# A change to a kernel

A Trainium2 kernel in Tile for eight cores. Each change is traced through the code before it is run; then its result is given, and at the end why.

## The inputs

From the reference program:

~~~python
kernel_name = 'mk_cond_resid_d2_seqx_r8_35dda5'
~~~

The reference program's inputs, by name, type and shape, before any split over the cores:

~~~text
x: bfloat16 [128, 32, 128]
cond_1024: bfloat16 [128, 128]
L0_cond_gate_w: bfloat16 [384, 4]
L0_cond_gate_b: bfloat16 [4]
L0_cond_time_w: bfloat16 [128, 8]
L0_cond_time_b: bfloat16 [8]
L0_cond_ew1: bfloat16 [4, 128, 512]
L0_cond_eb1: bfloat16 [4, 512]
L0_cond_ew2: bfloat16 [4, 512, 128]
L0_cond_eb2: bfloat16 [4, 128]
L0_cond_sw1: bfloat16 [128, 512]
L0_cond_sb1: bfloat16 [512]
L0_cond_sw2: bfloat16 [512, 128]
L0_cond_sb2: bfloat16 [128]
L1_cond_router_W: bfloat16 [256, 8]
L1_cond_router_bias: bfloat16 [8]
L1_cond_w1: bfloat16 [128, 256]
L1_cond_w3: bfloat16 [128, 256]
L1_cond_w2: bfloat16 [256, 128]
L1_cond_W1e: bfloat16 [8, 128, 128]
L1_cond_W2e: bfloat16 [8, 128, 128]
~~~

## The kernel

This version passes the check below.

~~~python
import numpy as np
import ml_dtypes
import concourse.bass as bass
from concourse import mybir
from concourse.replica_groups import get_cc_xor_peer_info
BF = mybir.dt.bfloat16
F32 = mybir.dt.float32
AF = mybir.ActivationFunctionType
OP = mybir.AluOpType
AX = mybir.AxisListType
EI = mybir.EngineType
def input_shard_spec():
    ax = ("core_a", "core_b", "hbm")
    return {"x": (ax, None, None), "cond_1024": (ax, None)}
def _consts():
    P = np.arange(128)
    q, b = P // 16, P % 16
    ident6 = 6.0 * np.eye(128)
    sel = np.zeros((128, 4, 3, 16))
    for j in range(4):
        l = q * 4 + j
        head, wrist = l < 10, (l >= 10) & (l < 20)
        sel[P, j, 0, b] = 1.0
        sel[P, j, 1, b] = ~wrist
        sel[P, j, 2, b] = ~head
    tie = np.tile(np.arange(8) * 2.0**-22, (128, 1))
    return np.concatenate([ident6, sel.reshape(128, 192), tie], axis=1).astype(ml_dtypes.bfloat16)
RNG = {
    0: [(0, 512)], 3: [(0, 512)], 4: [(0, 512)],
    1: [(0, 96), (160, 320), (416, 512)],
    2: [(96, 256), (320, 512)],
}
CUT = {
    0: [(0, 256), (256, 512)],
    1: [(0, 96), (160, 256), (256, 320), (416, 512)],
    2: [(96, 256), (320, 512)],
}
ORDER = [0, 3, 1, 2, 4]
def kernel(tc, ins, outs):
    nc = tc.nc
    out = outs[0]
    g = {k.replace("L0_cond_", "a_").replace("L1_cond_", "b_"): v for k, v in ins.items()}
    cdram = nc.inline_tensor(_consts(), name="kconsts")
    with (
        tc.sbuf_pool(name="w", bufs=1) as wp,
        tc.sbuf_pool(name="s", bufs=1) as sp,
        tc.sbuf_pool(name="hb", bufs=2) as hp,
        tc.sbuf_pool(name="he", bufs=4) as hep,
        tc.psum_pool(name="ph", bufs=3) as ph,
        tc.psum_pool(name="py", bufs=3) as py,
        tc.psum_pool(name="pa", bufs=1) as pa,
        tc.psum_pool(name="pm", bufs=1) as pm,
        tc.manual_schedule(engines={EI.PE, EI.Activation, EI.SP, EI.DVE}),
    ):
        x_tok = sp.tile([128, 4, 128], BF, name="x_tok")
        nc.sync.dma_start(out=x_tok[:].rearrange("p j d -> p (j d)"), in_=g["x"].rearrange("b (q j) d -> q b (j d)", j=4))
        ew1 = [wp.tile([128, 512], BF, name=f"ew1_{e}") for e in range(5)]
        ew2 = [wp.tile([128, 4, 128], BF, name=f"ew2_{e}") for e in range(5)]
        def ld1(eng, e):
            eng.dma_start(out=ew1[e][:], in_=g["a_ew1"][e, :, :] if e < 4 else g["a_sw1"][:, :])
        def ld2(eng, e):
            s = g["a_ew2"][e, :, :] if e < 4 else g["a_sw2"][:, :]
            eng.dma_start(out=ew2[e][:].rearrange("p c d -> p (c d)"), in_=s.rearrange("(p c) d -> p (c d)", c=4))
        cst = wp.tile([128, 328], BF, name="cst")
        ident6 = cst[:, 0:128]
        tie = cst[:, 320:328]
        sel = cst[:, 128:320].rearrange("p (j s) -> p j s", j=4)
        b1h = sp.tile([128, 5, 4], BF, name="b1h")
        b2h = sp.tile([128, 5], BF, name="b2h")
        tc_tok = sp.tile([16, 128], BF, name="tc_tok")
        gw = sp.tile([128, 3, 4], BF, name="gw")
        tw = sp.tile([128, 8], BF, name="tw")
        rw = sp.tile([128, 2, 8], BF, name="rw")
        brow = sp.tile([1, 12], BF, name="brow")
        rb = sp.tile([128, 8], BF, name="rb")
        w1 = wp.tile([128, 256], BF, name="w1")
        w3 = wp.tile([128, 256], BF, name="w3")
        w2 = wp.tile([128, 2, 128], BF, name="w2")
        we1 = wp.tile([128, 8, 128], BF, name="we1")
        we2 = wp.tile([128, 8, 128], BF, name="we2")
        ident = sp.tile([128, 128], BF, name="ident")
        nc.gpsimd.memset(ident[:], 1.0)
        nc.gpsimd.affine_select(out=ident[:], in_=ident[:], compare_op=OP.is_equal, fill=0.0, base=0,
                                pattern=[[-1, 128]], channel_multiplier=1)
        with nc.allow_non_contiguous_dma(reason="small vectors"):
            ld1(nc.scalar, 0)
            nc.sync.dma_start(out=b1h[:, 0:4, :], in_=g["a_eb1"].rearrange("e (p c) -> p e c", c=4))
            ld2(nc.sync, 0)
            nc.sync.dma_start(out=cst[:], in_=cdram[:, :])
            nc.sync.dma_start(out=gw[:], in_=g["a_gate_w"].rearrange("(k d) e -> d k e", k=3))
            ld1(nc.sync, 3)
            nc.sync.dma_start(out=tc_tok[:], in_=g["cond_1024"][:, :])
            ld2(nc.sync, 3)
            for e in (1, 2, 4):
                ld1(nc.sync, e)
                ld2(nc.sync, e)
            nc.sync.dma_start(out=b1h[:, 4, :], in_=g["a_sb1"].rearrange("(p c) -> p c", c=4))
            nc.gpsimd.dma_start(out=tw[:], in_=g["a_time_w"][:, :])
            nc.gpsimd.dma_start(out=brow[:, 0:4], in_=g["a_gate_b"][None, :])
            nc.gpsimd.dma_start(out=brow[:, 4:12], in_=g["a_time_b"][None, :])
            nc.gpsimd.dma_start(out=b2h[:, 0:4], in_=g["a_eb2"].rearrange("e d -> d e"))
            nc.gpsimd.dma_start(out=b2h[:, 4:5], in_=g["a_sb2"][:, None])
            nc.gpsimd.dma_start(out=rw[:], in_=g["b_router_W"].rearrange("(k d) e -> d k e", k=2))
            nc.gpsimd.dma_start(out=rb[:], in_=g["b_router_bias"][None, :].broadcast_to([128, 8]))
            nc.sync.dma_start(out=w1[:], in_=g["b_w1"][:, :])
            nc.sync.dma_start(out=w3[:], in_=g["b_w3"][:, :])
            nc.sync.dma_start(out=we1[:], in_=g["b_W1e"].rearrange("e c h -> c e h"))
            nc.sync.dma_start(out=w2[:].rearrange("p c d -> p (c d)"), in_=g["b_w2"].rearrange("(p c) d -> p (c d)", c=2))
            nc.sync.dma_start(out=we2[:], in_=g["b_W2e"].rearrange("e h c -> h e c"))
        zt = sp.tile([128, 512], BF, name="zt")
        nc.vector.memset(zt[:], 0.0)
        warm = sp.tile([128, 1], F32, name="warm")
        nc.vector.memset(warm[:], 0.0)
        warm2 = sp.tile([128, 1], F32, name="warm2")
        nc.scalar.activation(out=warm2[:], in_=warm[:], func=AF.Gelu_apprx_tanh)
        ebase = sp.tile([16, 4], F32, name="ebase")
        nc.vector.memset(ebase[:], float(np.float32(np.e)))
        zz = sp.tile([16, 8], F32, name="zz")
        nc.vector.memset(zz[:, 4:8], -3e38)
        ones32 = sp.tile([16, 128], F32, name="ones32")
        nc.vector.memset(ones32[:], 1.0)
        pw = ph.tile([128, 512], F32, name="pw", tag="h")
        for n in (512, 512, 512, 512, 192):
            nc.tensor.matmul(pw[:, 0:n], lhsT=zt[:, 0:128], rhs=zt[:, 0:n], start=True, stop=True)
        pt = [ph.tile([128, 2, 8, 16], BF, name="pt", tag="h") for _ in range(2)]
        for j in range(4):
            nc.tensor.transpose(pt[j // 2][:, j % 2, :, :].rearrange("d q b -> d (q b)"), x_tok[:, j, :], ident[:])
        xT = sp.tile([128, 2, 8, 2, 16], BF, name="xT")
        nc.vector.tensor_copy(out=xT[:, 0].rearrange("d q j b -> d j q b"), in_=pt[0][:])
        nc.scalar.copy(out=xT[:, 1].rearrange("d q j b -> d j q b"), in_=pt[1][:])
        xTf = xT[:].rearrange("d h q j b -> d (h q j b)")
        pw2 = ph.tile([128, 512], F32, name="pw2", tag="h")
        nc.tensor.matmul(pw2[:, 0:384], lhsT=zt[:, 0:128], rhs=zt[:, 0:384], start=True, stop=True)
        b1 = sp.tile([128, 5, 4], F32, name="b1")
        nc.vector.tensor_copy(out=b1[:, 0:4, :], in_=b1h[:, 0:4, :])
        b2 = sp.tile([128, 5], F32, name="b2")
        gw32 = sp.tile([128, 3, 4], F32, name="gw32")
        tw32 = sp.tile([128, 8], F32, name="tw32")
        brow32 = sp.tile([1, 12], F32, name="brow32")
        U = [(e, c) for e in ORDER[:4] for c in range(4)] + [(4, u) for u in range(4)]
        NU = len(U)
        pst, hst, yst = {}, {}, {}
        def w1_mm(k):
            e, c = U[k]
            p = ph.tile([128, 512], F32, name="p_h", tag="h")
            pst[k] = p
            if e == 4:
                h, cp = c // 2, c % 2
                for s in range(2):
                    nc.tensor.matmul(p[:, 256 * s:256 * s + 256], lhsT=ew1[4][:, 2 * cp + s::4], rhs=xTf[:, 256 * h:256 * h + 256], start=(s == 0), stop=True, skip_group_check=True)
                return
            o = 0
            for a_, b_ in ([(0, 256), (256, 512)] if k == 0 else RNG[e]):
                nc.tensor.matmul(p[:, o:o + b_ - a_], lhsT=ew1[e][:, c::4], rhs=xTf[:, a_:b_], start=(o == 0), stop=True, skip_group_check=True)
                o += b_ - a_
        def width(e):
            return sum(b_ - a_ for a_, b_ in RNG[e])
        def gelu0(k, s=None):
            e, c = U[k]
            p = pst[k]
            if e not in hst:
                hst[e] = hp.tile([128, 4, 512], BF, name="h", tag="h")
            if e == 4:
                h, cp = c // 2, c % 2
                for s_ in range(2) if s is None else [s]:
                    nc.scalar.activation(out=hst[4][:, 2 * cp + s_, 256 * h:256 * h + 256], in_=p[:, 256 * s_:256 * s_ + 256], func=AF.Gelu_apprx_tanh, bias=b1[:, 4, 2 * cp + s_:2 * cp + s_ + 1])
                return
            n = width(e)
            nc.scalar.activation(out=hst[e][:, c, 0:n], in_=p[:, 0:n], func=AF.Gelu_apprx_tanh, bias=b1[:, e, c:c + 1])
        def w2_mm(k):
            e, c = U[k]
            if e == 4:
                h, cp = c // 2, c % 2
                for s in range(2):
                    cc_ = 2 * cp + s
                    mm(acc_at(256 * h, 256 * h + 256), ew2[4][:, cc_, :], hst[4][:, cc_, 256 * h:256 * h + 256], start=(cc_ == 0), stop=(cc_ == 3))
                return
            if c == 0:
                yst[e] = py.tile([128, 512], F32, name="p_y", tag="y")
            n = width(e)
            nc.tensor.matmul(yst[e][:, 0:n], lhsT=ew2[e][:, c, :], rhs=hst[e][:, c, 0:n], start=(c == 0), stop=(c == 3), skip_group_check=True)
        acc = {}
        def acc_at(a_, b_):
            h = a_ // 256
            if h not in acc:
                acc[h] = (py if h else pa).tile([128, 256], F32, name="acc", tag="y" if h else "a")
            return acc[h][:, a_ - 256 * h:b_ - 256 * h]
        misc = pm.tile([128, 512], F32, name="misc", tag="m")
        pagg, ptc, plg, pgb = misc[:, 0:48], misc[:, 48:64], misc[0:16, 64:76], misc[:, 128:192]
        prt = misc[:, 192:224].rearrange("p (j e) -> p j e", j=4)
        def mm(out, lhsT, rhs, start=False, stop=True):
            nc.tensor.matmul(out, lhsT=lhsT, rhs=rhs, start=start, stop=stop, skip_group_check=True)
        w1_mm(0)
        w1_mm(1)
        for j in range(4):
            mm(pagg, x_tok[:, j, :], sel[:, j, :], start=(j == 0))
        gelu0(0)
        w1_mm(2)
        mm(ptc, tc_tok[:], ident[0:16, 0:16])
        w2_mm(0)
        agg = sp.tile([128, 48], F32, name="agg")
        nc.vector.tensor_scalar(out=agg[:, 0:16], in0=pagg[:, 0:16], scalar1=1.0 / 32, scalar2=None, op0=OP.mult)
        nc.vector.tensor_scalar(out=agg[:, 16:48], in0=pagg[:, 16:48], scalar1=1.0 / 22, scalar2=None, op0=OP.mult)
        nc.vector.tensor_scalar(out=tw32[:], in0=tw[:], scalar1=0.5, scalar2=None, op0=OP.mult)
        nc.vector.tensor_copy(out=gw32[:], in_=gw[:])
        gelu0(1)
        w1_mm(3)
        w2_mm(1)
        th = sp.tile([128, 16], F32, name="th")
        nc.scalar.activation(out=th[:], in_=ptc, func=AF.Tanh, scale=0.5)
        gelu0(2)
        si = sp.tile([128, 16], F32, name="si")
        nc.vector.scalar_tensor_tensor(out=si[:], in0=th[:], scalar=1.0, in1=ptc, op0=OP.add, op1=OP.mult)
        nc.vector.tensor_copy(out=brow32[:, 0:8], in_=brow[:, 0:8])
        nc.vector.tensor_tensor(out=brow32[:, 8:12], in0=brow[:, 8:12], in1=tie[0:1, 0:4], op=OP.subtract)
        w1_mm(4)
        mm(plg[:, 0:12], ones32[0:1, 0:16], brow32[:, 0:12])
        mm(plg[:, 4:12], si[:], tw32[:])
        for k in range(3):
            mm(plg[:, 0:4], agg[:, 16 * k:16 * k + 16], gw32[:, k, :])
        tcr = sp.tile([128, 16, 8], BF, name="tcr")
        nc.vector.tensor_copy(out=tcr[:], in_=ptc.unsqueeze(2).broadcast_to([128, 16, 8]))
        w2_mm(2)
        gelu0(3)
        w1_mm(5)
        w2_mm(3)
        lg = sp.tile([16, 4], F32, name="lg")
        nc.vector.tensor_copy(out=lg[:], in_=plg[:, 0:4])
        z = zz[:, 0:4]
        nc.vector.scalar_tensor_tensor(out=z, in0=plg[:, 4:8], scalar=1.0, in1=lg[:], op0=OP.add, op1=OP.mult)
        nc.vector.tensor_tensor(out=z, in0=z, in1=plg[:, 8:12], op=OP.add)
        m8 = sp.tile([16, 8], F32, name="m8")
        nc.vector.max(out=m8[:], in_=zz[:])
        zs = sp.tile([16, 4], F32, name="zs")
        nc.vector.tensor_scalar(out=zs[:], in0=z, scalar1=m8[:, 0:1], scalar2=None, op0=OP.subtract)
        E4 = sp.tile([16, 4], F32, name="E4")
        nc.gpsimd.tensor_tensor(out=E4[:], in0=ebase[:], in1=zs[:], op=OP.pow)
        nc.vector.tensor_copy(out=b2[:], in_=b2h[:])
        nc.vector.tensor_copy(out=b1[:, 4, :], in_=b1h[:, 4, :])
        xJ = sp.tile([128, 4, 16, 8], BF, name="xJ")
        for h in range(2):
            nc.gpsimd.tensor_copy(out=xJ[:, 2 * h:2 * h + 2].rearrange("d j b q -> d j q b"), in_=xT[:, h].rearrange("d q j b -> d j q b"))
        we = sp.tile([16, 4], F32, name="we")
        ss = sp.tile([16, 2], F32, name="ss")
        nc.vector.scalar_tensor_tensor(out=we[:], in0=z, scalar=m8[:, 1:2], in1=E4[:], op0=OP.is_ge, op1=OP.mult, accum_out=ss[:, 0:1])
        nc.vector.tensor_reduce(out=ss[:, 1:2], in_=E4[:], axis=AX.X, op=OP.add)
        dn = sp.tile([16, 1], F32, name="dn")
        nc.vector.scalar_tensor_tensor(out=dn[:], in0=ss[:, 1:2], scalar=1e-8, in1=ss[:, 0:1], op0=OP.mult, op1=OP.add)
        nc.vector.reciprocal(out=dn[:], in_=dn[:])
        W4 = sp.tile([16, 4, 16], F32, name="W4")
        nc.vector.scalar_tensor_tensor(out=W4[:], in0=we[:].unsqueeze(2).broadcast_to([16, 4, 16]), scalar=dn[:],
                                       in1=ident[0:16, 0:16].unsqueeze(1).broadcast_to([16, 4, 16]), op0=OP.mult, op1=OP.mult)
        gbc = sp.tile([128, 4, 16], F32, name="gbc")
        rbp = sp.tile([128, 8], F32, name="rbp")
        tg = {}
        def gate(e):
            n = width(e)
            tg[e] = hep.tile([128, 512], BF, name="tg", tag="tg")
            nc.vector.scalar_tensor_tensor(
                out=tg[e][:, 0:n].rearrange("p (l b) -> p l b", b=16), in0=yst[e][:, 0:n].rearrange("p (l b) -> p l b", b=16),
                scalar=b2[:, e:e + 1], in1=gbc[:, e, :].unsqueeze(1).broadcast_to([128, n // 16, 16]), op0=OP.add, op1=OP.mult)
        def add_gated(e, h):
            o = 0
            for a_, b_ in CUT[e]:
                if a_ // 256 == h:
                    mm(acc_at(a_, b_), ident[:], tg[e][:, o:o + b_ - a_], stop=False)
                o += b_ - a_
        lo = sp.tile([128, 2, 2, 16, 8], BF, name="lo")
        x1 = sp.tile([128, 2, 2, 16, 8], BF, name="x1")
        x1f = x1[:].rearrange("d h j b q -> d (h j b q)")
        lof = lo[:].rearrange("d h j b q -> d (h j b q)")
        def half(t, h):
            return t[h][:].rearrange("d (q j b) -> d q j b", q=8, j=2)
        def make_x1(h):
            nc.vector.tensor_scalar(out=lo[:, h].rearrange("d j b q -> d q j b"), in0=half(acc, h), scalar1=b2[:, 4:5], scalar2=None, op0=OP.add)
            nc.vector.tensor_tensor(out=x1f[:, 256 * h:256 * h + 256], in0=lof[:, 256 * h:256 * h + 256],
                                    in1=xJ[:].rearrange("d j b q -> d (j b q)")[:, 256 * h:256 * h + 256], op=OP.add)
        p13, u1s, v = {}, {}, {}
        def sh_w(h, which, pool, tag):
            p = pool.tile([128, 2, 256], F32, name="p_sh", tag=tag)
            w = (w1, w3)[which]
            for c in range(2):
                mm(p[:, c, :], w[:, c::2], x1f[:, 256 * h:256 * h + 256], start=(c == 0))
            p13.setdefault(h, []).append(p)
        def sh_tanh(h):
            u1s[h] = hp.tile([128, 2, 256], F32, name="u1", tag="u1")
            nc.scalar.activation(out=u1s[h][:], in_=p13[h][0][:], func=AF.Tanh, scale=0.5)
        def sh_p3(h):
            p13[h].append(hp.tile([128, 2, 256], BF, name="p3s", tag="p3s"))
            nc.scalar.copy(out=p13[h][2][:], in_=p13[h][1][:])
        def sh_a(h):
            v[h] = hp.tile([128, 2, 256], BF, name="v1", tag="v1")
            nc.vector.scalar_tensor_tensor(out=v[h][:], in0=u1s[h][:], scalar=1.0, in1=p13[h][0][:], op0=OP.add, op1=OP.mult)
        def sh_v(h):
            eng = nc.gpsimd if len(p13[h]) == 3 else nc.vector
            eng.tensor_tensor(out=v[h][:], in0=v[h][:], in1=p13[h][-1][:], op=OP.mult)
        def sh_mul(h):
            sh_a(h)
            sh_v(h)
        def rt_mm(h):
            for j in (2 * h, 2 * h + 1):
                mm(prt[:, j, :], lof[:, 128 * j:128 * j + 128], rw[:, 0, :])
        R = [128, 4, 8]
        u4, u2, S, wt, qt, s2, ms, mc, mx = [sp.tile(R, F32, name=n) for n in ("u4", "u2", "S", "wt", "qt", "s2", "ms", "mc", "mx")]
        den, rr, cb = [sp.tile([128, 4], F32, name=n) for n in ("den", "rr", "cb")]
        comb = sp.tile(R, BF, name="comb")
        def per_tok(t):
            return t[:].unsqueeze(2).broadcast_to(R)
        def rt_tanh():
            nc.scalar.activation(out=u4[:], in_=prt, func=AF.Tanh, scale=0.25)
            nc.scalar.activation(out=u2[:], in_=prt, func=AF.Tanh, scale=0.5)
        def rt_a():
            nc.gpsimd.tensor_tensor(out=qt[:], in0=u4[:], in1=u4[:], op=OP.mult)
            nc.gpsimd.tensor_scalar(out=qt[:], in0=qt[:], scalar1=1.0, scalar2=None, op0=OP.add)
            nc.vector.tensor_scalar(out=wt[:], in0=u4[:], scalar1=1.0, scalar2=None, op0=OP.add)
            nc.vector.scalar_tensor_tensor(out=S[:], in0=u2[:], scalar=0.5, in1=rbp[:].unsqueeze(1).broadcast_to(R), op0=OP.mult, op1=OP.add)
            nc.vector.tensor_tensor(out=wt[:], in0=wt[:], in1=wt[:], op=OP.mult)
            for j in range(4):
                nc.vector.max(out=mx[:, j, :], in_=S[:, j, :])
            nc.vector.reciprocal(out=qt[:], in_=qt[:])
            nc.vector.tensor_tensor(out=mc[:], in0=S[:], in1=mx[:, :, 1:2].broadcast_to(R), op=OP.is_ge)
            nc.vector.tensor_tensor(out=s2[:], in0=wt[:], in1=qt[:], op=OP.mult)
            nc.vector.tensor_tensor(out=ms[:], in0=mc[:], in1=s2[:], op=OP.mult)
        def rt_b():
            nc.vector.tensor_reduce(out=den[:], in_=ms[:], axis=AX.X, op=OP.add)
            nc.vector.tensor_scalar(out=rr[:], in0=den[:], scalar1=0.5, scalar2=1e-9, op0=OP.mult, op1=OP.add)
            nc.vector.tensor_scalar(out=cb[:], in0=den[:], scalar1=2e-9, scalar2=None, op0=OP.is_le)
            nc.vector.reciprocal(out=rr[:], in_=rr[:])
            nc.vector.tensor_tensor(out=mc[:], in0=mc[:], in1=per_tok(cb), op=OP.mult)
            nc.vector.tensor_tensor(out=ms[:], in0=ms[:], in1=per_tok(rr), op=OP.mult)
            nc.vector.tensor_tensor(out=comb[:], in0=ms[:], in1=mc[:], op=OP.max)
        gelu0(4)
        w1_mm(6)
        w2_mm(4)
        for k in range(5, 16):
            gelu0(k)
            w1_mm(k + 2)
            if k == 10:
                mm(pgb, ones32[:], W4[:].rearrange("p e b -> p (e b)"))
                nc.vector.tensor_copy(out=gbc[:].rearrange("p e b -> p (e b)"), in_=pgb)
                gate(0)
            w2_mm(k)
            if k == 10:
                nc.vector.scalar_tensor_tensor(out=rbp[:], in0=rb[:], scalar=0.5, in1=tie, op0=OP.add, op1=OP.subtract)
                gate(3)
            if k == 11:
                mm(prt, tcr[:].rearrange("p b q -> p (b q)"), rw[:, 1, :].unsqueeze(1).broadcast_to([128, 4, 8]))
                for j in range(4):
                    mm(prt[:, j, :], xJ[:, j].rearrange("d b q -> d (b q)"), rw[:, 0, :])
            if k == 12:
                gate(1)
                nc.gpsimd.tensor_tensor(out=tg[0][:], in0=tg[0][:], in1=tg[3][:], op=OP.add)
            if k == 15:
                gate(2)
        gelu0(16)
        w1_mm(18)
        w2_mm(16)
        gelu0(17)
        for h in range(2):
            if h:
                w1_mm(19)
                gelu0(18)
                w2_mm(18)
            for e in (1, 2, 0):
                add_gated(e, h)
            if h:
                rt_mm(0)
                sh_w(0, 0, py, "y")
                sh_w(0, 1, py, "y")
                gelu0(19)
                w2_mm(19)
            else:
                w2_mm(17)
            make_x1(h)
        warm4 = sp.tile([128, 1], F32, name="warm4")
        nc.scalar.activation(out=warm4[:], in_=hst[4][:, 3, 511:512], func=AF.Gelu)
        hes, bcs = {}, {}
        oacc = [pa.tile([128, 2, 128], F32, name="oaccA", tag="a"), None]
        def e_w(h, i):
            p = ph.tile([128, 2, 256], F32, name="p_e", tag="h")
            for s in range(2):
                mm(p[:, s, :], we1[:, 2 * i + s, :], x1f[:, 256 * h:256 * h + 256], start=(s == 0))
            hes[h, i] = p
        def e_g(h, i):
            p = hes[h, i]
            he = sp.tile([128, 2, 256], BF, name=f"he{h}{i}")
            nc.scalar.activation(out=he[:], in_=p[:], func=AF.Gelu)
            hes[h, i] = he
        def accum(h, t, rhs, first=False, last=False):
            for j in range(2):
                mm(oacc[h][:, j, :], t[:, 128 * j:128 * j + 128], rhs, start=(first and j == 0), stop=(last and j == 1))
        def bc_mm(h, i, pool=py, tag="y"):
            bc = pool.tile([128, 2, 256], BF, name="bc", tag=tag)
            for s in range(2):
                for j in range(2):
                    nc.tensor.transpose(bc[:, s, 128 * j:128 * j + 128], comb[:, 2 * h + j, 2 * i + s:2 * i + s + 1].broadcast_to([128, 128]), ident[:])
            bcs[h, i] = bc
        def gmul(h, i):
            hg = hep.tile([128, 2, 256], BF, name="hg", tag="hg")
            nc.vector.tensor_tensor(out=hg[:], in0=hes.pop((h, i))[:], in1=bcs[h, i][:], op=OP.mult)
            bcs[h, i] = hg
        def e_acc(h, i):
            hg = bcs.pop((h, i))
            for s in range(2):
                accum(h, hg[:, s, :], we2[:, 2 * i + s, :], last=(i == 3 and s == 1))
        def res_acc(h):
            accum(h, x1f[:, 256 * h:256 * h + 256], ident6, first=True)
        def sh_acc(h):
            for c in range(2):
                accum(h, v[h][:, c, :], w2[:, c, :])
        osb = sp.tile([128, 2, 256], BF, name="osb")
        def evac(h):
            nc.scalar.mul(out=osb[:, h, :], in_=oacc[h][:].rearrange("p j d -> p (j d)"), mul=1.0 / 6)
        def keep_warm(h, n):
            for _ in range(n):
                mm(oacc[h][:].rearrange("p j d -> p (j d)"), zt[:, 0:128], zt[:, 0:256])
        e_w(0, 0)
        e_w(0, 1)
        rt_mm(1)
        rt_tanh()
        e_g(0, 0)
        rt_a()
        rt_b()
        e_w(0, 2)
        res_acc(0)
        sh_tanh(0)
        e_g(0, 1)
        sh_p3(0)
        sh_mul(0)
        sh_w(1, 0, pm, "m")
        keep_warm(0, 3)
        sh_w(1, 1, ph, "h")
        e_g(0, 2)
        sh_tanh(1)
        e_w(0, 3)
        e_g(0, 3)
        e_w(1, 0)
        sh_p3(1)
        e_g(1, 0)
        bc_mm(0, 0)
        gmul(0, 0)
        bc_mm(0, 1)
        gmul(0, 1)
        sh_mul(1)
        e_w(1, 1)
        e_g(1, 1)
        e_acc(0, 0)
        bc_mm(0, 2)
        gmul(0, 2)
        e_acc(0, 1)
        e_w(1, 2)
        e_g(1, 2)
        bc_mm(0, 3)
        gmul(0, 3)
        sh_acc(0)
        e_acc(0, 2)
        e_w(1, 3)
        e_g(1, 3)
        bc_mm(1, 0)
        gmul(1, 0)
        oacc[1] = pm.tile([128, 2, 128], F32, name="oaccB", tag="m")
        res_acc(1)
        bc_mm(1, 1)
        gmul(1, 1)
        e_acc(0, 3)
        evac(0)
        e_acc(1, 0)
        bc_mm(1, 2)
        gmul(1, 2)
        sh_acc(1)
        e_acc(1, 1)
        bc_mm(1, 3)
        gmul(1, 3)
        e_acc(1, 2)
        e_acc(1, 3)
        evac(1)
        every = sp.tile([128, 2, 7, 256], BF, name="every")
        odst = out.rearrange("(r b) (q j) d -> r b q (j d)", r=8, j=4)
        def dst(a_, b_, fs):
            return odst[a_:b_, :, :, fs].rearrange("r b q f -> (b q) r f")
        tot = [sum(bin(get_cc_xor_peer_info(r, r).peer_dma_mask).count("1") for r in rs) for rs in ((1, 2, 3), (4, 5, 6, 7))]
        with tc.collective(replica_groups=[list(range(8))], shared_outs=[every[:]], sems=4) as cc:
            for arm in tc.SwitchCoreId(engines=[EI.Pool, EI.SP], n=128):
                rank = arm.logical % 8
                if rank:
                    peer = get_cc_xor_peer_info(arm.logical, rank, node_id_4=arm.node_id_4)
                    for h in range(2):
                        cc.remote_dma(every[:, h, rank - 1, :], osb[:, h, :], remote_sem=cc.sems[2 * h + (rank > 3)], pid=peer.peer_pid,
                                      routing_id=peer.peer_routing_id, dma_engine_mask=peer.peer_dma_mask)
                else:
                    cc.wait_entry_barrier(synchronizes=[every[:]])
                    for h in range(2):
                        fs = slice(256 * h, 256 * h + 256)
                        nc.sync.dma_start(out=dst(0, 1, fs), in_=osb[:, h:h + 1, :])
                        for n, (a_, b_) in enumerate(((1, 4), (4, 8))):
                            cc.wait_inc(cc.sems[2 * h + n], tot[n], acquire=[every[:, h, a_ - 1:b_ - 1, :]])
                            nc.sync.dma_start(out=dst(a_, b_, fs), in_=every[:, h, a_ - 1:b_ - 1, :])
~~~

## The check

Each version is built for the chip and then run in the instruction-level simulator with its race detector on. The run must end, and the outputs must be finite and agree with the reference within bounds. A version can fail by a data race, a semaphore race, a deadlock, NaN or inf, wrong values, a read of memory that it has not written, or a refusal by the build. The simulator fills memory that was never written with NaN and refuses most reads of bytes that still belong to an earlier tile. Tile gives a tile its slot at its first write; tiles of one tag take their slots in the order in which the code first writes them, while other ready work may be reordered; a deadlock over slots is found when the kernel is built. The race detector takes semaphore waits and drains, with what follows from them, as order. Queue order serves between TensorE's matmuls and transposes, except in the row-tile case below; on another engine it does not order a compute instruction's write after an earlier compute instruction's read, whatever the distance. It also counts as data races, when nothing orders them, two engines on one PSUM bank and 32-partition quadrant, reads included; two matmuls from different row tiles of one tiling mode into one bank and quadrant; and two Pool instructions in which different Q7 cores both read or both write the same 16 partitions, the cores being counted from each operand's start partition. A wait on an engine's compute instruction covers its earlier compute instructions. Most reads of SBUF or PSUM bytes last written under another tensor's name are refused, padding included.

## Change 1, to the kernel above

~~~diff
--- before.py
+++ after.py
@@ -117,6 +117,9 @@
         nc.vector.memset(ebase[:], float(np.float32(np.e)))
         zz = sp.tile([16, 8], F32, name="zz")
         nc.vector.memset(zz[:, 4:8], -3e38)
+        pm1 = sp.tile([1, 32], BF, name="pm1")
+        nc.vector.memset(pm1[:, 0:16], 1.0)
+        nc.vector.memset(pm1[:, 16:32], -1.0)
         ones32 = sp.tile([16, 128], F32, name="ones32")
         nc.vector.memset(ones32[:], 1.0)
         pw = ph.tile([128, 512], F32, name="pw", tag="h")
@@ -131,12 +134,13 @@
         xTf = xT[:].rearrange("d h q j b -> d (h q j b)")
         pw2 = ph.tile([128, 512], F32, name="pw2", tag="h")
         nc.tensor.matmul(pw2[:, 0:384], lhsT=zt[:, 0:128], rhs=zt[:, 0:384], start=True, stop=True)
+        xJ = sp.tile([128, 4, 16, 8], BF, name="xJ")
+        nc.gpsimd.tensor_copy(out=xJ[:, 0:2].rearrange("d j b q -> d j q b"), in_=xT[:, 0].rearrange("d q j b -> d j q b"))
         b1 = sp.tile([128, 5, 4], F32, name="b1")
         nc.vector.tensor_copy(out=b1[:, 0:4, :], in_=b1h[:, 0:4, :])
         b2 = sp.tile([128, 5], F32, name="b2")
         gw32 = sp.tile([128, 3, 4], F32, name="gw32")
         tw32 = sp.tile([128, 8], F32, name="tw32")
-        brow32 = sp.tile([1, 12], F32, name="brow32")
         U = [(e, c) for e in ORDER[:4] for c in range(4)] + [(4, u) for u in range(4)]
         NU = len(U)
         pst, hst, yst = {}, {}, {}
@@ -186,7 +190,8 @@
                 acc[h] = (py if h else pa).tile([128, 256], F32, name="acc", tag="y" if h else "a")
             return acc[h][:, a_ - 256 * h:b_ - 256 * h]
         misc = pm.tile([128, 512], F32, name="misc", tag="m")
-        pagg, ptc, plg, pgb = misc[:, 0:48], misc[:, 48:64], misc[0:16, 64:76], misc[:, 128:192]
+        pagg, plg, pgb = misc[:, 0:48], misc[0:16, 64:76], misc[:, 128:192]
+        ptc = py.tile([128, 16], F32, name="ptc", tag="y")[:]
         prt = misc[:, 192:224].rearrange("p (j e) -> p j e", j=4)
         def mm(out, lhsT, rhs, start=False, stop=True):
             nc.tensor.matmul(out, lhsT=lhsT, rhs=rhs, start=start, stop=stop, skip_group_check=True)
@@ -196,7 +201,7 @@
             mm(pagg, x_tok[:, j, :], sel[:, j, :], start=(j == 0))
         gelu0(0)
         w1_mm(2)
-        mm(ptc, tc_tok[:], ident[0:16, 0:16])
+        mm(ptc, tc_tok[:], ident[0:16, 0:16], start=True)
         w2_mm(0)
         agg = sp.tile([128, 48], F32, name="agg")
         nc.vector.tensor_scalar(out=agg[:, 0:16], in0=pagg[:, 0:16], scalar1=1.0 / 32, scalar2=None, op0=OP.mult)
@@ -211,15 +216,12 @@
         gelu0(2)
         si = sp.tile([128, 16], F32, name="si")
         nc.vector.scalar_tensor_tensor(out=si[:], in0=th[:], scalar=1.0, in1=ptc, op0=OP.add, op1=OP.mult)
-        nc.vector.tensor_copy(out=brow32[:, 0:8], in_=brow[:, 0:8])
-        nc.vector.tensor_tensor(out=brow32[:, 8:12], in0=brow[:, 8:12], in1=tie[0:1, 0:4], op=OP.subtract)
         w1_mm(4)
-        mm(plg[:, 0:12], ones32[0:1, 0:16], brow32[:, 0:12])
+        mm(plg[:, 0:12], pm1[:, 0:16], brow[:, 0:12])
+        mm(plg[:, 8:12], pm1[:, 16:32], tie[0:1, 0:4])
         mm(plg[:, 4:12], si[:], tw32[:])
         for k in range(3):
             mm(plg[:, 0:4], agg[:, 16 * k:16 * k + 16], gw32[:, k, :])
-        tcr = sp.tile([128, 16, 8], BF, name="tcr")
-        nc.vector.tensor_copy(out=tcr[:], in_=ptc.unsqueeze(2).broadcast_to([128, 16, 8]))
         w2_mm(2)
         gelu0(3)
         w1_mm(5)
@@ -235,11 +237,11 @@
         nc.vector.tensor_scalar(out=zs[:], in0=z, scalar1=m8[:, 0:1], scalar2=None, op0=OP.subtract)
         E4 = sp.tile([16, 4], F32, name="E4")
         nc.gpsimd.tensor_tensor(out=E4[:], in0=ebase[:], in1=zs[:], op=OP.pow)
+        tcr = sp.tile([128, 16, 8], BF, name="tcr")
+        nc.vector.tensor_copy(out=tcr[:], in_=ptc.unsqueeze(2).broadcast_to([128, 16, 8]))
         nc.vector.tensor_copy(out=b2[:], in_=b2h[:])
         nc.vector.tensor_copy(out=b1[:, 4, :], in_=b1h[:, 4, :])
-        xJ = sp.tile([128, 4, 16, 8], BF, name="xJ")
-        for h in range(2):
-            nc.gpsimd.tensor_copy(out=xJ[:, 2 * h:2 * h + 2].rearrange("d j b q -> d j q b"), in_=xT[:, h].rearrange("d q j b -> d j q b"))
+        nc.gpsimd.tensor_copy(out=xJ[:, 2:4].rearrange("d j b q -> d j q b"), in_=xT[:, 1].rearrange("d q j b -> d j q b"))
         we = sp.tile([16, 4], F32, name="we")
         ss = sp.tile([16, 2], F32, name="ss")
         nc.vector.scalar_tensor_tensor(out=we[:], in0=z, scalar=m8[:, 1:2], in1=E4[:], op0=OP.is_ge, op1=OP.mult, accum_out=ss[:, 0:1])
@@ -320,14 +322,14 @@
             nc.vector.reciprocal(out=qt[:], in_=qt[:])
             nc.vector.tensor_tensor(out=mc[:], in0=S[:], in1=mx[:, :, 1:2].broadcast_to(R), op=OP.is_ge)
             nc.vector.tensor_tensor(out=s2[:], in0=wt[:], in1=qt[:], op=OP.mult)
-            nc.vector.tensor_tensor(out=ms[:], in0=mc[:], in1=s2[:], op=OP.mult)
         def rt_b():
+            nc.vector.scalar_tensor_tensor(out=ms[:], in0=s2[:], scalar=1e-9, in1=mc[:], op0=OP.add, op1=OP.mult)
+            nc.vector.scalar_tensor_tensor(out=s2[:], in0=s2[:], scalar=2.0, in1=mc[:], op0=OP.mult, op1=OP.mult)
             nc.vector.tensor_reduce(out=den[:], in_=ms[:], axis=AX.X, op=OP.add)
-            nc.vector.tensor_scalar(out=rr[:], in0=den[:], scalar1=0.5, scalar2=1e-9, op0=OP.mult, op1=OP.add)
-            nc.vector.tensor_scalar(out=cb[:], in0=den[:], scalar1=2e-9, scalar2=None, op0=OP.is_le)
-            nc.vector.reciprocal(out=rr[:], in_=rr[:])
+            nc.vector.reciprocal(out=rr[:], in_=den[:])
+            nc.vector.tensor_scalar(out=cb[:], in0=den[:], scalar1=4e-9, scalar2=None, op0=OP.is_le)
+            nc.vector.tensor_tensor(out=ms[:], in0=s2[:], in1=per_tok(rr), op=OP.mult)
             nc.vector.tensor_tensor(out=mc[:], in0=mc[:], in1=per_tok(cb), op=OP.mult)
-            nc.vector.tensor_tensor(out=ms[:], in0=ms[:], in1=per_tok(rr), op=OP.mult)
             nc.vector.tensor_tensor(out=comb[:], in0=ms[:], in1=mc[:], op=OP.max)
         gelu0(4)
         w1_mm(6)
@@ -335,13 +337,12 @@
         for k in range(5, 16):
             gelu0(k)
             w1_mm(k + 2)
-            if k == 10:
+            w2_mm(k)
+            if k == 8:
                 mm(pgb, ones32[:], W4[:].rearrange("p e b -> p (e b)"))
                 nc.vector.tensor_copy(out=gbc[:].rearrange("p e b -> p (e b)"), in_=pgb)
+                nc.vector.scalar_tensor_tensor(out=rbp[:], in0=rb[:], scalar=0.5, in1=tie, op0=OP.add, op1=OP.subtract)
                 gate(0)
-            w2_mm(k)
-            if k == 10:
-                nc.vector.scalar_tensor_tensor(out=rbp[:], in0=rb[:], scalar=0.5, in1=tie, op0=OP.add, op1=OP.subtract)
                 gate(3)
             if k == 11:
                 mm(prt, tcr[:].rearrange("p b q -> p (b q)"), rw[:, 1, :].unsqueeze(1).broadcast_to([128, 4, 8]))
@@ -356,22 +357,20 @@
         w1_mm(18)
         w2_mm(16)
         gelu0(17)
-        for h in range(2):
-            if h:
-                w1_mm(19)
-                gelu0(18)
-                w2_mm(18)
-            for e in (1, 2, 0):
-                add_gated(e, h)
-            if h:
-                rt_mm(0)
-                sh_w(0, 0, py, "y")
-                sh_w(0, 1, py, "y")
-                gelu0(19)
-                w2_mm(19)
-            else:
-                w2_mm(17)
-            make_x1(h)
+        for e in (1, 2, 0):
+            add_gated(e, 0)
+        w2_mm(17)
+        make_x1(0)
+        w1_mm(19)
+        gelu0(18)
+        for e in (1, 2, 0):
+            add_gated(e, 1)
+        w2_mm(18)
+        rt_mm(0)
+        gelu0(19)
+        sh_w(0, 0, py, "y")
+        w2_mm(19)
+        make_x1(1)
         warm4 = sp.tile([128, 1], F32, name="warm4")
         nc.scalar.activation(out=warm4[:], in_=hst[4][:, 3, 511:512], func=AF.Gelu)
         hes, bcs = {}, {}
@@ -416,6 +415,7 @@
                 mm(oacc[h][:].rearrange("p j d -> p (j d)"), zt[:, 0:128], zt[:, 0:256])
         e_w(0, 0)
         e_w(0, 1)
+        sh_w(0, 1, py, "y")
         rt_mm(1)
         rt_tanh()
         e_g(0, 0)
@@ -423,54 +423,55 @@
         rt_b()
         e_w(0, 2)
         res_acc(0)
+        e_g(0, 1)
         sh_tanh(0)
-        e_g(0, 1)
+        sh_w(1, 0, pm, "m")
+        e_w(0, 3)
+        keep_warm(0, 2)
+        e_g(0, 2)
+        e_w(1, 0)
+        e_g(0, 3)
         sh_p3(0)
         sh_mul(0)
-        sh_w(1, 0, pm, "m")
-        keep_warm(0, 3)
-        sh_w(1, 1, ph, "h")
-        e_g(0, 2)
-        sh_tanh(1)
-        e_w(0, 3)
-        e_g(0, 3)
-        e_w(1, 0)
-        sh_p3(1)
+        e_w(1, 1)
         e_g(1, 0)
+        e_w(1, 2)
+        e_g(1, 1)
         bc_mm(0, 0)
         gmul(0, 0)
         bc_mm(0, 1)
         gmul(0, 1)
-        sh_mul(1)
-        e_w(1, 1)
-        e_g(1, 1)
         e_acc(0, 0)
+        sh_tanh(1)
+        e_w(1, 3)
+        e_g(1, 2)
         bc_mm(0, 2)
         gmul(0, 2)
+        sh_a(1)
         e_acc(0, 1)
-        e_w(1, 2)
-        e_g(1, 2)
+        sh_w(1, 1, ph, "h")
+        sh_p3(1)
+        sh_v(1)
+        e_g(1, 3)
         bc_mm(0, 3)
         gmul(0, 3)
+        e_acc(0, 2)
         sh_acc(0)
-        e_acc(0, 2)
-        e_w(1, 3)
-        e_g(1, 3)
         bc_mm(1, 0)
         gmul(1, 0)
+        e_acc(0, 3)
+        evac(0)
         oacc[1] = pm.tile([128, 2, 128], F32, name="oaccB", tag="m")
         res_acc(1)
         bc_mm(1, 1)
         gmul(1, 1)
-        e_acc(0, 3)
-        evac(0)
         e_acc(1, 0)
         bc_mm(1, 2)
         gmul(1, 2)
-        sh_acc(1)
         e_acc(1, 1)
         bc_mm(1, 3)
         gmul(1, 3)
+        sh_acc(1)
         e_acc(1, 2)
         e_acc(1, 3)
         evac(1)
~~~

### Trace

1. The diff, in order.
 - Adds SBUF tile `pm1` [1,32] bf16, two DVE memsets.
 - Moves the `xJ` half-0 Pool copy up; drops `brow32`.
 - `ptc` leaves `misc` (tag m) for its own `py` tile (tag y, 3 slots), and its matmul gets `start=True`.
 - The bias enters `plg` through two bf16 K=1 matmuls.
 - `tcr` copy moves below `E4`; the `xJ` half-1 copy stays there.
 - Router normalisation rewritten (`ms`, `s2`, `den`, `rr`, `cb`).
 - `pgb`, `gbc`, `rbp`, `gate(0)`, `gate(3)` move from k=10 to k=8, after `w2_mm(8)`.
 - The two-trip half loop is unrolled and reordered; it touches `acc[0]` (tag a) and `acc[1]` (tag y).
 - The tail is reordered: tags h, y, m, a.

2. `pm1`: partition 0 only, both halves memset before `mm(plg[:, 0:12], pm1[:, 0:16], brow[:, 0:12])`. Both operands are bf16, K=1, M=16, N=12; `brow` columns 0:4 and 4:12 come from two DMAs. The second matmul gives -1 × `tie[0:1, 0:4]` into columns 8:12. Is a start missing on `plg`? `pagg`'s j=0 matmul has `start=True` and M=128, so it clears the bits of the whole bank on all four quadrants, as the Trainium skill's PSUM page states. Columns 64:76 are then overwritten by the first matmul and added to by the later ones. Closed.

3. `ptc` on tag y. First-write order is now ptc, yst[0], yst[3], yst[1], yst[2], acc[1], p_sh(0,0), p_sh(0,1), bc(0,0)... With three slots: ptc s0, yst[0] s1, yst[3] s2, yst[1] (k=8) s0 again. Do ptc's readers all come before k=8? `th`, `si` and `tcr` do; `tcr` follows `zs` on DVE, which needs only `plg`, issued on PE long before k=8. yst[2] (k=12) takes s1 after `gate(0)`, at k=8. acc[1] takes s2 after `gate(3)`, also k=8. p_sh(0,0) needs `gate(1)` (k=12) and p_sh(0,1) needs `gate(2)` (k=15). No cycle. `ptc` has its own start, so its bits are sound.

4. `xJ`: its half-0 source `xT[:, 0]` is written by the DVE copy above it; half 1 by the ACT copy. Both precede their Pool reads, all SBUF. Closed.

5. Router algebra. Old: m·s2/(0.5·Σ(m·s2)+1e-9). New den = Σ m(s2+1e-9) = Σ m·s2 + 2e-9 for two selected, and comb = 2·m·s2/den, the same. `cb` at 4e-9 matches the old 2e-9. `ms` reads `s2` before the in-place doubling, both on DVE with Tile's dependencies. Closed.

6. Gates at k=8. `gate(0)` needs `yst[0]` (finished at k=3), `gate(3)` `yst[3]` (finished at k=7), `gbc` from `pgb`, and `W4`, whose chain was issued earlier. `rbp` reads `rb`, `tie`. tg uses four of four slots: 0, 3, 1, 2. Closed.

7. Unrolled halves, half 0. `w2_mm(16)`: c=0, h=0, cp=0, so cc_=0 with `start=(cc_ == 0)`, then cc_=1. That opens `acc[0]`. `add_gated(e, 0)` adds with start False, `w2_mm(17)` gives cc_=2 and 3, `make_x1(0)` reads. Same group as before: sound.

8. Half 1. The old order was `w1_mm(19)`, `gelu0(18)`, `w2_mm(18)`, then `add_gated(e, h)`. The new one is `add_gated(e, 1)` for e=1, 2, 0 and only afterwards `w2_mm(18)`. Who opens the bank of `acc[1]`? `add_gated(1, 1)` calls `acc_at(256, 320)`, which creates the tile, then `mm(acc_at(a_, b_), ident[:], tg[e][:, o:o + b_ - a_], stop=False)`; `mm` defaults to `start=False`. So the first access to the new tile is an accumulating matmul.

9. What do the bits of that slot say? By step 3 it last held yst[3], written over 512 columns on 128 partitions by `w2_mm(4)`..`w2_mm(7)`, the first with start. Any other y slot held a yst as well. The gates' reads on DVE do not change bits, so all are set. The Trainium skill's PSUM page says a matmul without `first_mm` adds where the bit is set. Columns 0:64 of `acc[1]` therefore get yst[3]'s numbers plus the gated tile: the matmul reads bytes last written as yst[3].

10. Does a later line mend it? `w2_mm(18)`: c=2, h=1, cp=0, cc_=0, `start=True` on `acc_at(256, 512)`, all 256 columns. It clears the bits and overwrites, so the stale sums go, but so do the gated terms of experts 1, 2 and 0+3. `w2_mm(19)` adds only cc_=2 and 3. `make_x1(1)` would then read the shared expert alone: finite, but missing all four routed experts for half of the tokens. Even if the stale accumulate were let through, the values would be wrong.

11. Tail, tag h: p17, p18, p19, then e_w(0,0), (0,1), (0,2), (0,3), (1,0), (1,1), (1,2), (1,3), sh_w(1,1). Each needs the tile three earlier read: e_w(0,3) needs `e_g(0, 0)`, e_w(1,0) `e_g(0, 1)`, e_w(1,1) `e_g(0, 2)`, e_w(1,2) `e_g(0, 3)`, e_w(1,3) `e_g(1, 0)`, sh_w(1,1) `e_g(1, 1)`; all are issued above. Tag m: misc, then sh_w(1,0) after `rt_tanh`, then oaccB after `sh_a(1)`. Tag y: bc(0,0) after `make_x1(1)`, bc(0,1) after `sh_a(0)`, bc(0,2) after `sh_p3(0)`. `p13[1]` holds three entries at `sh_v(1)`, so Pool reads the SBUF copy. No deadlock.

12. Weighing. The single fault is the order in half 1, certain on every schedule because PE is scheduled by hand. It is met first at `add_gated(1, 1)`, an accumulate onto another tile's bytes with bits set, which a simulator that follows the bits and owners should refuse as a read. If it does not count that accumulate as a read, the lost gated terms give wrong values instead. The forecast is the refused read, with wrong values the near alternative.

Verdict before the run: it reads memory that it has not written, or goes out of bounds (chance of passing: 3 in 100).

### Result

The version read memory that it had not written, or went out of bounds.

~~~text
concourse.bass_interp.WorkerFailure: Worker process crashed during simulation: 1 (exit code 1), 2 (exit code 1), 3 (exit code 1), 4 (exit code 1), 5 (exit code 1), 6 (exit code 1), 7 (exit code 1), 8 (exit code 1)
Worker 1 raised RuntimeError: Attempt to read data for psum tensor acc_410 (id: 32) accessed memory that's potentially conflicting with
- p_y_305 (line 183, id: 15)
(The other workers' errors are in this exception's `raised`, and on stderr.)
~~~

## Trying a fix

Steps 8 to 10 found this: worker 1's message names `acc_410`, that is `acc[1]`, against `p_y_305`, line 183, step 9's earlier yst tile. A repair must open the bank once, over all 256 columns, before any add. Expert 0's piece (256, 512) can, so the early gated adds stay and `w2_mm(18)` must not start again.

~~~diff
--- before.py
+++ after.py
@@ -178,5 +178,5 @@
                 for s in range(2):
                     cc_ = 2 * cp + s
-                    mm(acc_at(256 * h, 256 * h + 256), ew2[4][:, cc_, :], hst[4][:, cc_, 256 * h:256 * h + 256], start=(cc_ == 0), stop=(cc_ == 3))
+                    mm(acc_at(256 * h, 256 * h + 256), ew2[4][:, cc_, :], hst[4][:, cc_, 256 * h:256 * h + 256], start=(h == 0 and cc_ == 0), stop=(cc_ == 3))
                 return
             if c == 0:
@@ -266,5 +266,5 @@
             for a_, b_ in CUT[e]:
                 if a_ // 256 == h:
-                    mm(acc_at(a_, b_), ident[:], tg[e][:, o:o + b_ - a_], stop=False)
+                    mm(acc_at(a_, b_), ident[:], tg[e][:, o:o + b_ - a_], start=(h == 1 and e == 0), stop=False)
                 o += b_ - a_
         lo = sp.tile([128, 2, 2, 16, 8], BF, name="lo")
@@ -364,5 +364,5 @@
         w1_mm(19)
         gelu0(18)
-        for e in (1, 2, 0):
+        for e in (0, 1, 2):
             add_gated(e, 1)
         w2_mm(18)
~~~

`add_gated(0, 1)` now starts and overwrites all 256 columns of `acc[1]`. Experts 1 and 2, then `w2_mm(18)` and `w2_mm(19)`, add to the tile's own numbers, and nothing clears them. Half 0 keeps its old start. No tile or slot is added. The fp32 additions change order, which could only matter for near ties in the router. What remains is a fault later in the reordered tail; the slot orders recounted there show no cycle, so a pass is likely. Chance of passing: 89 in 100.

The patched version passed the check.

The message and the pass bear out the missing start. The late start follows from the code and the PSUM rule alone, since the failing run stopped at the refused read before `w2_mm(18)` could show its effect. The patch cures both and keeps the gated adds ahead of `w2_mm(18)`; it gives up only the order (1, 2, 0) within half 1.

One point was too strong: a repair need not open "over all 256 columns". Starting on expert 1's 64 columns would also do by the PSUM rule, as `start=(o == 0)` does in `w1_mm`. Moving `w2_mm(18)` back was another place. The patched version was not run on a chip.

## Why change 1 failed

The deciding rule is the Trainium skill's PSUM page: a matmul without `first_mm` adds where the written bit is set, and one with `first_mm` clears the bits of the whole bank on the quadrants it writes. The refusal itself is the check's. A chip would be harmed too: by the same page the late start discards the gated sums with no error (not run). In the first kernel `w2_mm(18)` stood before `add_gated`, which protected these lines.

The trace in hindsight. Steps 8 and 9 decided it, and they hold: the order of `add_gated(e, 1)` before `w2_mm(18)`, the `start=False` default, and bits left set by a `yst` tile. Step 10's lost gated terms are a second effect of the same order; the patched version does not have it, since `w2_mm(18)` no longer starts.

Recounted, the slot list of step 11 holds, and the patched version built and ran with it.

The result settles step 12's doubt: the accumulate is counted as a read and refused. The message's `p_y_305` is `yst[3]`, as step 9 had it.

To carry over. When matmuls of one PSUM accumulation group are reordered, check that the first one issued on the new tile carries start, and that no other start falls in that bank and its quadrants before the group's last add. On trn2 a tile that VectorE has set to zero, with no start on any of its matmuls, also serves by the same page.
